# A change to a kernel

A Trainium2 kernel in Tile for eight cores. Each change is traced through the code before it is run; then its result is given, and at the end why.

## The inputs

From the reference program:

~~~python
kernel_name = 'mk_seq_preln_d1_jaxref_r8_60642f'
_drawn_inputs = setup_float32
def setup_float32(seed: int=0):
    np.random.seed(seed)
    _w = jnp.asarray
    def _L0_attn_setup():
        import jax, jax.numpy as jnp
        import numpy as np
        COSINE_SIM_SCALE = 8.0
        LN_EPS = 1e-05
        HEADS = 8
        def _l2norm(t, eps=1e-12):
            return t * jax.lax.rsqrt(jnp.sum(t * t, axis=-1, keepdims=True) + eps)
        key = jax.random.key(0)
        k1, k2, k3 = jax.random.split(key, 3)
        b, n, dim = (2, 256, 128)
        inner = 64
        return {'x': jax.random.normal(k1, (b, n, dim), dtype=jnp.float32), 'ln_w': jnp.ones((dim,), dtype=jnp.float32), 'ln_b': jnp.zeros((dim,), dtype=jnp.float32), 'w_qkv': jax.random.normal(k2, (dim, 3 * inner), dtype=jnp.float32) * 0.02, 'w_out': jax.random.normal(k3, (inner, dim), dtype=jnp.float32) * 0.02}
    _L0_attn_in = _L0_attn_setup()
    def _L0_ffn_setup():
        import jax, jax.numpy as jnp
        import numpy as np
        D, H, O, E, TOPK = (128, 512, 128, 8, 2)
        B, S = (4, 128)
        key = jax.random.key(0)
        ks = jax.random.split(key, 12)
        std = 0.02
        return {'hidden_states': jax.random.normal(ks[0], (B, S, D), dtype=jnp.float32), 'norm_weight': jnp.ones((D,), dtype=jnp.float32), 'router_w': jax.random.normal(ks[1], (E, D), dtype=jnp.float32) * std, 'sw1': jax.random.normal(ks[2], (D, H), dtype=jnp.float32) * (1.0 / np.sqrt(D)), 'sb1': jnp.zeros((H,), dtype=jnp.float32), 'sw2': jax.random.normal(ks[3], (H, O), dtype=jnp.float32) * (1.0 / np.sqrt(H)), 'sb2': jnp.zeros((O,), dtype=jnp.float32), 'ew1': jax.random.normal(ks[4], (E, D, H), dtype=jnp.float32) * (1.0 / np.sqrt(D)), 'eb1': jnp.zeros((E, H), dtype=jnp.float32), 'ew2': jax.random.normal(ks[5], (E, H, O), dtype=jnp.float32) * (1.0 / np.sqrt(H)), 'eb2': jnp.zeros((E, O), dtype=jnp.float32)}
    _L0_ffn_in = _L0_ffn_setup()
    _d = {'L0_attn_x': _L0_attn_in['x'], 'L0_attn_ln_w': _L0_attn_in['ln_w'], 'L0_attn_ln_b': _L0_attn_in['ln_b'], 'L0_attn_w_qkv': _L0_attn_in['w_qkv'], 'L0_attn_w_out': _L0_attn_in['w_out'], 'L0_ffn_norm_weight': _L0_ffn_in['norm_weight'], 'L0_ffn_router_w': _L0_ffn_in['router_w'], 'L0_ffn_sw1': _L0_ffn_in['sw1'], 'L0_ffn_sb1': _L0_ffn_in['sb1'], 'L0_ffn_sw2': _L0_ffn_in['sw2'], 'L0_ffn_sb2': _L0_ffn_in['sb2'], 'L0_ffn_ew1': _L0_ffn_in['ew1'], 'L0_ffn_eb1': _L0_ffn_in['eb1'], 'L0_ffn_ew2': _L0_ffn_in['ew2'], 'L0_ffn_eb2': _L0_ffn_in['eb2']}
    _x0 = _d['L0_attn_x']
    _d['L0_attn_x'] = jax.random.normal(jax.random.fold_in(jax.random.key(0), 1), (32, 256, 128), dtype=_x0.dtype)
    del _x0
    return _d
def setup_float32(seed=0):
    import zlib
    import numpy as np
    out = dict(_drawn_inputs(seed))
    spreads = {'L0_attn_ln_w': (1.0, 0.2),
     'L0_attn_ln_b': (0.0, 0.277),
     'L0_ffn_norm_weight': (1.0, 0.2),
     'L0_ffn_sb1': (0.0, 0.1),
     'L0_ffn_sb2': (0.0, 0.1),
     'L0_ffn_eb1': (0.0, 0.1),
     'L0_ffn_eb2': (0.0, 0.1)}
    factors = {}
    for name, (base, spread) in spreads.items():
        noise = np.random.default_rng([zlib.crc32(name.encode()), seed]).standard_normal(out[name].shape)
        drawn = base * np.exp(spread * noise) if base else spread * noise
        out[name] = jnp.asarray(drawn.astype(out[name].dtype))
    for name, factor in factors.items():
        out[name] = (out[name] * factor).astype(out[name].dtype)
    return out
def setup_inputs():
    return {k: jnp.asarray(v).astype(jnp.bfloat16) for k, v in setup_float32(0).items()}
~~~

## The kernel

This version passes the check below.

~~~python
from concourse import mybir
from concourse.masks import make_identity
ACT = mybir.ActivationFunctionType
ALU = mybir.AluOpType
AX = mybir.AxisListType
F32 = mybir.dt.float32
BF = mybir.dt.bfloat16
def input_shard_spec():
    return {"L0_attn_x": (("core_a", "core_b", "hbm"), None, None)}
def kernel(tc, ins, outs):
    nc = tc.nc
    out = outs[0]
    x_d = ins["L0_attn_x"]
    P, D, H, E, NB = 128, 128, 512, 8, 4
    NE = E + 1
    EPS = 1e-5
    import contextlib
    with contextlib.ExitStack() as st:
        cp = st.enter_context(tc.sbuf_pool(name="const", bufs=1))
        wk = st.enter_context(tc.sbuf_pool(name="work", bufs=4))
        hp = st.enter_context(tc.sbuf_pool(name="hid", bufs=4))
        dp = st.enter_context(tc.tile_pool(name="dram", bufs=2, space=mybir_dram()))
        ps_s = st.enter_context(tc.psum_pool(name="ps_s", bufs=2))
        ps_a = st.enter_context(tc.psum_pool(name="ps_a", bufs=2))
        ps_h = st.enter_context(tc.psum_pool(name="ps_h", bufs=2))
        ps_y = st.enter_context(tc.psum_pool(name="ps_y", bufs=2))
        nc.scalar.preload_act_table_set("natural_log_exp_and_others")
        x_sb = cp.tile([P, NB, 2, D], BF, name="x_sb")
        rows = cp.tile([3 + E, D], BF, name="rows")
        wqkv = cp.tile([D, 192], BF, name="wqkv")
        w1r = cp.tile([D, NE, H], BF, name="w1r")
        w2 = cp.tile([P, NE, 4, D], BF, name="w2")
        wout = cp.tile([P, D], BF, name="wout")
        b1 = cp.tile([1, NE, H], BF, name="b1")
        b2 = cp.tile([P, D], BF, name="b2")
        ident = cp.tile([P, P], BF, name="ident")
        make_identity(nc, ident[:])
        nc.sync.dma_start(out=x_sb[:, 0, :, :], in_=x_d[0, :, :].rearrange("(t p) d -> p t d", p=P))
        for i, n in enumerate(("L0_attn_ln_w", "L0_attn_ln_b", "L0_ffn_norm_weight")):
            nc.scalar.dma_start(out=rows[i:i + 1, :], in_=ins[n][:].unsqueeze(0))
        nc.scalar.dma_start(out=rows[3:, :], in_=ins["L0_ffn_router_w"][:, :])
        nc.scalar.preload_act_table_set("natural_log_exp_and_others")
        nc.sync.dma_start(out=wqkv[:], in_=ins["L0_attn_w_qkv"][:, :])
        nc.sync.dma_start(out=x_sb[:, 1:4, :, :].rearrange("p b t d -> p (b t) d"),
                          in_=x_d[1:4, :, :].rearrange("b (t p) d -> p (b t) d", p=P))
        nc.sync.dma_start(out=w1r[:, 0, :], in_=ins["L0_ffn_sw1"][:, :])
        nc.sync.dma_start(out=b1[:, 0, :], in_=ins["L0_ffn_sb1"][:].unsqueeze(0))
        nc.sync.dma_start(out=b1[:, 1:NE, :], in_=ins["L0_ffn_eb1"][:, :].unsqueeze(0))
        for e in range(0, E, 2):
            nc.sync.dma_start(out=w1r[:, 1 + e:3 + e, :], in_=ins["L0_ffn_ew1"][e:e + 2, :, :].rearrange("e d h -> d e h"))
        nc.gpsimd.memset(wout[:], 0.0)
        nc.gpsimd.memset(b2[:], 0.0)
        nc.sync.dma_start(out=wout[0:64, :], in_=ins["L0_attn_w_out"][:, :])
        nc.sync.dma_start(out=w2[:, 0, :, :], in_=ins["L0_ffn_sw2"][:, :].rearrange("(p c) o -> p c o", c=4))
        for e in range(0, E, 4):
            nc.sync.dma_start(out=w2[:, 1 + e:5 + e, :, :],
                              in_=ins["L0_ffn_ew2"][e:e + 4, :, :].rearrange("e (p c) o -> p e c o", c=4))
        epsc = cp.tile([P, 3], F32, name="epsc")
        nc.gpsimd.memset(epsc[:, 0:1], EPS * EPS)
        nc.gpsimd.memset(epsc[:, 1:2], 1e-12)
        nc.gpsimd.memset(epsc[:, 2:3], 1e-8 * EPS)
        onesd = cp.tile([1, P], BF, name="onesd")
        nc.gpsimd.memset(onesd[:], 1.0 / D)
        qkp, vaug, combp, onp = [], [], [], []
        for i in range(NB):
            qkp.append(cp.tile([P, 2, 2, 8, 32], BF, name=f"qkp{i}"))
            vaug.append(cp.tile([P, 2, 8, 9], BF, name=f"vaug{i}"))
            combp.append(cp.tile([P, 2, P], BF, name=f"combp{i}"))
            onp.append(cp.tile([P, 2, P], BF, name=f"onp{i}"))
        for i in range(NB):
            eng = nc.vector if i == 0 else nc.gpsimd
            eng.memset(qkp[i][:], 0.0)
            eng.memset(qkp[i][:, :, 0, :, 8:9], -1.0)
            eng.memset(qkp[i][:, :, 1, :, 8:9], 1.0)
            eng.memset(vaug[i][:, :, :, 8:9], 1.0)
        nc.sync.dma_start(out=b2[0:E, :], in_=ins["L0_ffn_eb2"][:, :])
        nc.sync.dma_start(out=b2[E:E + 1, :], in_=ins["L0_ffn_sb2"][:].unsqueeze(0))
        for i in range(NB):
            nc.gpsimd.memset(onp[i][:], 0.0)
            nc.gpsimd.memset(combp[i][:], 0.0)
            nc.gpsimd.memset(combp[i][:, :, E:E + 1], 1.0)
        rev = cp.tile([P, E], F32, name="rev")
        for e in range(E):
            nc.gpsimd.memset(rev[:, e:e + 1], float(E - e))
        cols_ps = ps_a.tile([P, 12], BF, name="cols_ps", tag="a")
        nc.tensor.transpose(cols_ps[:, 0:3 + E], rows[:], ident[0:3 + E, 0:3 + E])
        colf = cp.tile([P, 3 + E], F32, name="colf")
        nc.vector.tensor_copy(out=colf[:], in_=cols_ps[:, 0:3 + E])
        lnw, lnb, nw = colf[:, 0:1], colf[:, 1:2], colf[:, 2:3]
        cT = cp.tile([P, P], BF, name="cT")
        nc.vector.tensor_scalar(cT[:], ident[:], -1.0 / D, nw, ALU.add, ALU.mult)
        cTf = cp.tile([P, P], F32, name="cTf")
        nc.vector.tensor_scalar(cTf[:], ident[:], -1.0 / D, nw, ALU.add, ALU.mult)
        rhl = cp.tile([P, 2, E], BF, name="rhl")
        def router():
            rC_ps = ps_a.tile([P, E], F32, name="rC_ps", tag="a")
            nc.tensor.matmul(rC_ps[:], cTf[:], colf[:, 3:3 + E], start=True, stop=True)
            nc.vector.tensor_copy(out=rhl[:, 0, :], in_=rC_ps[:])
            nc.vector.tensor_tensor(rhl[:, 1, :], rC_ps[:], rhl[:, 0, :], ALU.subtract)
        router()
        w1 = cp.tile([D, NE, 4, P], BF, name="w1")
        def prep():
            for e in range(NE):
                ps = ps_h.tile([P, H], F32, name="w1ps", tag="h")
                nc.tensor.matmul(ps[:], cT[:], w1r[:, e, :], start=True, stop=False)
                nc.tensor.matmul(ps[:], onesd[:], b1[:, e, :], start=False, stop=True)
                nc.scalar.copy(w1[:, e, :, :], ps[:].rearrange("d (p c) -> d c p", c=4))
                yield 1.0
        every = cp.tile([P, NB, 8, 2 * D], BF, name="every")
        mine = cp.tile([P, NB, 2, D], BF, name="mine")
        revb = rev[:].unsqueeze(1).to_broadcast([P, 2, E])
        state = [dict() for _ in range(NB)]
        def attn(b):
            s = state[b]
            i = b
            st6 = wk.tile([P, 2, 6], F32, name="st6")
            mv = wk.tile([P, 2, 2], F32, name="mv")
            for t in range(2):
                nc.vector.bn_stats(st6[:, t, :], x_sb[:, b, t, :])
                nc.vector.bn_aggr(mv[:, t, :], st6[:, t, :])
            rs1 = wk.tile([P, 2], F32, name="rs1")
            nc.scalar.activation(rs1[:], mv[:, :, 1], ACT.Ln, bias=epsc[:, 0:1], scale=1.0 + EPS)
            nc.scalar.activation(rs1[:], rs1[:], ACT.Exp, scale=-0.5)
            xn = wk.tile([P, 2, D], BF, name="xn")
            for t in range(2):
                eng = nc.vector if b == 0 else nc.gpsimd
                eng.tensor_scalar(xn[:, t, :], x_sb[:, b, t, :], mv[:, t, 0:1], rs1[:, t:t + 1], ALU.subtract, ALU.mult)
            yield 1.6
            xT_ps = ps_a.tile([P, 2, P], BF, name="xT_ps", tag="a")
            for t in range(2):
                nc.tensor.transpose(xT_ps[:, t, :], xn[:, t, :], ident[:])
            xT = wk.tile([P, 2, P], BF, name="xT")
            nc.vector.tensor_scalar(xT[:], xT_ps[:], lnw, lnb, ALU.mult, ALU.add)
            yield 0.7
            qkv_ps = ps_a.tile([P, 2, 192], F32, name="qkv_ps", tag="a")
            for t in range(2):
                nc.tensor.matmul(qkv_ps[:, t, :], xT[:, t, :], wqkv[:], start=True, stop=True)
            sq = wk.tile([P, 2, P], F32, name="sq")
            nc.scalar.activation(sq[:], qkv_ps[:, :, 0:128], ACT.Square)
            nc.scalar.copy(vaug[i][:, :, :, 0:8], qkv_ps[:, :, 128:192].rearrange("p t (h d) -> p t h d", d=8))
            ss = wk.tile([P, 32], F32, name="ss")
            nc.vector.tensor_reduce(ss[:], sq[:].rearrange("p t (g d) -> p (t g) d", d=8), AX.X, ALU.add)
            nc.scalar.activation(ss[:], ss[:], ACT.Ln, bias=epsc[:, 1:2])
            nc.scalar.activation(ss[:], ss[:], ACT.Exp, scale=-0.5)
            for t in range(2):
                nc.vector.tensor_tensor(
                    qkp[i][:, t, :, :, 0:8].rearrange("p q h d -> p (q h) d"),
                    qkv_ps[:, t, 0:128].rearrange("p (g d) -> p g d", d=8),
                    ss[:, t * 16:(t + 1) * 16].unsqueeze(2).to_broadcast([P, 16, 8]), ALU.mult)
        def attn2(b):
            s = state[b]
            i = b
            qT_ps = ps_a.tile([P, 2, 2, 256], BF, name="qT_ps", tag="a")
            for t in range(2):
                for q in range(2):
                    for g in range(2):
                        nc.tensor.transpose(
                            qT_ps[:, q, g, t * 128:(t + 1) * 128],
                            qkp[i][:, t, q, g * 4:(g + 1) * 4, :].rearrange("p h d -> p (h d)"), ident[:])
            qT = wk.tile([P, 2, 2, 256], BF, name="qT")
            nc.vector.tensor_copy(out=qT[:, :, 0, :], in_=qT_ps[:, :, 0, :])
            nc.scalar.copy(qT[:, :, 1, :], qT_ps[:, :, 1, :])
            yield 1.3
            pT0 = wk.tile([P, 4, 2, 256], BF, name="pT0")
            pT1 = wk.tile([P, 4, 2, 128], BF, name="pT1")
            for r in range(4):
                s0 = ps_s.tile([P, 2, 256], F32, name="s0", tag="s")
                for g in range(2):
                    nc.tensor.matmul(s0[:, g, :], qT[32 * r:32 * r + 32, 1, g, 0:128], qT[32 * r:32 * r + 32, 0, g, :],
                                     start=True, stop=True, tile_position=(32 * r, 0))
                nc.scalar.activation(pT0[:, r, :, :], s0[:], ACT.Exp, scale=8.0)
                yield 0.5
            nc.gpsimd.affine_select(out=pT0[:, :, :, 0:128], in_=pT0[:, :, :, 0:128], pattern=[[0, 8], [1, 128]],
                                    compare_op=ALU.is_ge, fill=0.0, base=0, channel_multiplier=-1)
            for r in range(4):
                s1 = ps_s.tile([P, 2, 128], F32, name="s1", tag="s")
                for g in range(2):
                    nc.tensor.matmul(s1[:, g, :], qT[32 * r:32 * r + 32, 1, g, 128:256], qT[32 * r:32 * r + 32, 0, g, 128:256],
                                     start=True, stop=True, tile_position=(32 * r, 0))
                nc.scalar.activation(pT1[:, r, :, :], s1[:], ACT.Exp, scale=8.0)
                yield 0.3
            nc.gpsimd.affine_select(out=pT1[:], in_=pT1[:], pattern=[[0, 8], [1, 128]],
                                    compare_op=ALU.is_ge, fill=0.0, base=0, channel_multiplier=-1)
            yield 1.2
            o_ps = ps_a.tile([P, 2, 8, 9], F32, name="o_ps", tag="a")
            for r in range(4):
                for g in range(2):
                    h = g * 4 + r
                    nc.tensor.matmul(o_ps[:, 0, h, :], pT0[:, r, g, 0:128], vaug[i][:, 0, h, :], start=True, stop=True)
                    nc.tensor.matmul(o_ps[:, 1, h, :], pT0[:, r, g, 128:256], vaug[i][:, 0, h, :], start=True, stop=False)
                    nc.tensor.matmul(o_ps[:, 1, h, :], pT1[:, r, g, :], vaug[i][:, 1, h, :], start=False, stop=True)
            rec = wk.tile([P, 2, 8], F32, name="rec")
            nc.vector.reciprocal(rec[:], o_ps[:, :, :, 8])
            nc.vector.tensor_tensor(onp[i][:, :, 0:64].rearrange("p t (h d) -> p t h d", d=8), o_ps[:, :, :, 0:8],
                                    rec[:].unsqueeze(3).to_broadcast([P, 2, 8, 8]), ALU.mult)
            yield 1.3
            oT_ps = ps_a.tile([P, 2, P], BF, name="oT_ps", tag="a")
            for t in range(2):
                nc.tensor.transpose(oT_ps[:, t, :], onp[i][:, t, :], ident[:])
            oT = wk.tile([P, 2, P], BF, name="oT")
            nc.vector.tensor_copy(out=oT[:], in_=oT_ps[:])
            yield 0.7
            pr = ps_a.tile([P, 2, D], F32, name="pr", tag="a")
            for t in range(2):
                nc.tensor.matmul(pr[:, t, :], oT[:, t, :], wout[:], start=True, stop=True)
            x1 = cp.tile([P, 2, D], F32, name=f"x1_{b}")
            nc.vector.tensor_tensor(x1[:], pr[:], x_sb[:, b, :, :], ALU.add)
            s["x1"] = x1
            st6 = wk.tile([P, 2, 6], F32, name="st6b")
            mv = wk.tile([P, 2, 2], F32, name="mvb")
            for t in range(2):
                nc.vector.bn_stats(st6[:, t, :], x1[:, t, :])
                nc.vector.bn_aggr(mv[:, t, :], st6[:, t, :])
            rs2 = wk.tile([P, 2], F32, name="rs2")
            nc.scalar.activation(rs2[:], mv[:, :, 1], ACT.Ln, bias=epsc[:, 2:3], scale=1.0 + 1e-8)
            nc.scalar.activation(rs2[:], rs2[:], ACT.Exp, scale=-0.5)
            cc = wk.tile([P, 2], F32, name="cc")
            nc.vector.scalar_tensor_tensor(cc[:], mv[:, :, 0], -1.0, rs2[:], ALU.mult, ALU.mult)
            nc.vector.tensor_scalar(cc[:], cc[:], 1.0, None, ALU.add)
            vf = wk.tile([P, 2, D], F32, name="vf")
            vhl = wk.tile([P, 2, 2, D], BF, name="vhl")
            for t in range(2):
                nc.vector.tensor_scalar(vhl[:, 0, t, :], x1[:, t, :], rs2[:, t:t + 1], cc[:, t:t + 1], ALU.mult, ALU.add)
                nc.gpsimd.tensor_scalar(vf[:, t, :], x1[:, t, :], rs2[:, t:t + 1], cc[:, t:t + 1], ALU.mult, ALU.add)
            nc.gpsimd.tensor_tensor(vhl[:, 1, :, :], vf[:], vhl[:, 0, :, :], ALU.subtract)
            yield 2.5
            vT = wk.tile([P, 2, 256], BF, name="vT")
            for q in range(2):
                vT_ps = ps_a.tile([P, 2, P], BF, name="vT_ps", tag="a")
                for t in range(2):
                    nc.tensor.transpose(vT_ps[:, t, :], vhl[:, q, t, :], ident[:])
                nc.vector.tensor_copy(out=vT[:, q, :], in_=vT_ps[:].rearrange("p t f -> p (t f)"))
            s["vT"] = vT
            yield 0.7
            lg = ps_a.tile([P, 2, E], F32, name="lg", tag="a")
            for t in range(2):
                hi = vT[:, 0, t * 128:(t + 1) * 128]
                lo = vT[:, 1, t * 128:(t + 1) * 128]
                nc.tensor.matmul(lg[:, t, :], hi, rhl[:, 0, :], start=True, stop=False)
                nc.tensor.matmul(lg[:, t, :], hi, rhl[:, 1, :], start=False, stop=False)
                nc.tensor.matmul(lg[:, t, :], lo, rhl[:, 0, :], start=False, stop=True)
            p = wk.tile([P, 2, E], F32, name="p")
            nc.scalar.activation(p[:], lg[:], ACT.Exp, scale=-1.0)
            nc.vector.tensor_scalar(p[:], p[:], 1.0, None, ALU.add)
            nc.vector.reciprocal(p[:], p[:])
            def first_max(src, nm):
                m = wk.tile([P, 2], F32, name="m" + nm)
                nc.vector.tensor_reduce(m[:], src[:], AX.X, ALU.max)
                eq = wk.tile([P, 2, E], F32, name="eq" + nm)
                nc.vector.tensor_tensor(eq[:], src[:], m[:].unsqueeze(2).to_broadcast([P, 2, E]), ALU.is_equal)
                nc.vector.tensor_tensor(eq[:], eq[:], revb, ALU.mult)
                rm = wk.tile([P, 2], F32, name="rm" + nm)
                nc.vector.tensor_reduce(rm[:], eq[:], AX.X, ALU.max)
                f = wk.tile([P, 2, E], F32, name="f" + nm)
                nc.vector.tensor_tensor(f[:], eq[:], rm[:].unsqueeze(2).to_broadcast([P, 2, E]), ALU.is_equal)
                return m, f
            m1, f1 = first_max(p, "1")
            p2 = wk.tile([P, 2, E], F32, name="p2")
            nc.vector.scalar_tensor_tensor(p2[:], f1[:], -2.0, p[:], ALU.mult, ALU.add)
            m2, f2 = first_max(p2, "2")
            nc.vector.tensor_tensor(f1[:], f1[:], f2[:], ALU.add)
            nc.vector.tensor_tensor(f1[:], f1[:], p[:], ALU.mult)
            nc.vector.scalar_tensor_tensor(m1[:], m1[:], 1e-6, m2[:], ALU.add, ALU.add)
            nc.vector.reciprocal(m1[:], m1[:])
            comb = wk.tile([P, 2, E], F32, name="comb")
            nc.vector.tensor_tensor(comb[:], f1[:], m1[:].unsqueeze(2).to_broadcast([P, 2, E]), ALU.mult)
            nc.vector.tensor_copy(out=combp[i][:, :, 0:E], in_=comb[:])
            s["comb"] = comb
            yield 4.0
            cT_ps = ps_a.tile([P, 2, P], BF, name="cT_ps", tag="a")
            for t in range(2):
                nc.tensor.transpose(cT_ps[:, t, :], combp[i][:, t, :], ident[:])
            combT = wk.tile([P, 2, P], BF, name="combT")
            nc.vector.tensor_copy(out=combT[:], in_=cT_ps[:])
            s["combT"] = combT
            if b in LATE:
                return
            cd = dp.tile([E, 256], BF, name="cd")
            nc.sync.dma_start(out=cd[:, :], in_=combT[0:E, :, :].rearrange("e t p -> e (t p)"))
            cB = wk.tile([P, E, 256], BF, name="cB")
            nc.sync.dma_start(out=cB[:].rearrange("p e f -> p (e f)"), in_=cd[:, :].rearrange("e f -> (e f)").partition_broadcast(P))
            xe = wk.tile([P, E, 256], BF, name="xe")
            for e in range(0, E, 2):
                nc.gpsimd.tensor_tensor(xe[:, e:e + 2, :], cB[:, e:e + 2, :],
                                        vT[:, 0, :].unsqueeze(1).to_broadcast([P, 2, 256]), ALU.mult)
            s["xe"] = xe
        cnt = [0]
        def ffn(b):
            s = state[b]
            late = b in LATE
            acc = cp.tile([P, 2, D], F32, name=f"acc_{b}") if late else None
            steps = [(e, c2) for e in range(NE) for c2 in range(2)]
            hq = []
            yy = {}
            if not late:
                y = ps_y.tile([P, 2, D], F32, name="y")
                for e in range(NE):
                    yy[e] = y
            def layer1(e, c2):
                rhs = s["vT"][:, 0, :] if late or e == 0 else s["xe"][:, e - 1, :]
                hps = ps_h.tile([P, 2, 256], F32, name="hps", tag="h")
                for k in range(2):
                    nc.tensor.matmul(hps[:, k, :], w1[:, e, 2 * c2 + k, :], rhs, start=True, stop=True)
                h = hp.tile([P, 2, 256], BF, name="h")
                cnt[0] += 1
                if cnt[0] % 5 in (1, 3):
                    nc.vector.tensor_scalar(h[:], hps[:], 0.0, None, ALU.max)
                else:
                    nc.scalar.activation(h[:], hps[:], ACT.Relu)
                return h
            def layer2(e, c2, h):
                if late and c2 == 0:
                    yy[e] = ps_y.tile([P, 2, D], F32, name="y")
                y = yy[e]
                lastc = (late or e == NE - 1) and c2 == 1
                for k in range(2):
                    for t in range(2):
                        nc.tensor.matmul(y[:, t, :], h[:, k, t * 128:(t + 1) * 128], w2[:, e, 2 * c2 + k, :],
                                         start=(t == 0 and k == 0 and c2 == 0 and (late or e == 0)),
                                         stop=lastc and k == 1 and (late), skip_group_check=True)
                if late and c2 == 1:
                    if e == 0:
                        nc.vector.tensor_tensor(acc[:], y[:], s["x1"][:], ALU.add)
                    else:
                        for t in range(2):
                            nc.vector.scalar_tensor_tensor(acc[:, t, :], y[:, t, :], s["comb"][:, t, e - 1:e], acc[:, t, :],
                                                           ALU.mult, ALU.add)
            for n, (e, c2) in enumerate(steps):
                hq.append((e, c2, layer1(e, c2)))
                if len(hq) > 2:
                    layer2(*hq.pop(0))
                yield 0.5
            for q in hq:
                layer2(*q)
            if late:
                y = ps_y.tile([P, 2, D], F32, name="y")
            for t in range(2):
                nc.tensor.matmul(y[:, t, :], s["combT"][:, t, :], b2[:], start=(late and t == 0), stop=True, skip_group_check=True)
            nc.vector.tensor_tensor(mine[:, b, :, :], y[:], acc[:] if late else s["x1"][:], ALU.add)
            yield 0.5
        def merge(*gens):
            live = list(gens)
            while live:
                for g in list(live):
                    try:
                        next(g)
                    except StopIteration:
                        live.remove(g)
        LATE = (0,)
        merge(attn(0), attn(1))
        merge(attn(2), attn(3))
        merge(attn2(0), attn2(1), prep())
        merge(attn2(2), attn2(3))
        with tc.collective(replica_groups=[list(range(8))], shared_outs=[every[:]], sems=NB) as cc:
            for b in range(NB):
                merge(ffn(b))
                cc.remote_dma_broadcast_einops(every[:, b, :, :], mine[:, b, :, :].rearrange("p t d -> p (t d)"), remote_sem=cc.sems[b],
                                               repeat="R p f -> S p R f")
            for b in range(NB):
                cc.wait_inc(cc.sems[b], 16, acquire=[every[:, b, :, :]])
        for b in range(NB):
            for k in range(2):
                eng = nc.sync if k else nc.scalar
                eng.dma_start(out=out[:, :, :].rearrange("(r b) (t p) d -> b t p r d", b=NB, p=P)[b, k, :, :, :],
                              in_=every[:, b, :, :].rearrange("p r (t d) -> p t r d", d=D)[:, k, :, :])
def mybir_dram():
    import concourse.bass as bass
    return bass.MemoryType.DRAM
~~~

## The check

Each version is built for the chip and then run in the instruction-level simulator with its race detector on. The run must end, and the outputs must be finite and agree with the reference within bounds. A version can fail by a data race, a semaphore race, a deadlock, NaN or inf, wrong values, a read of memory that it has not written, or a refusal by the build. The simulator fills memory that was never written with NaN and refuses most reads of bytes that still belong to an earlier tile. Tile gives a tile its slot at its first write; tiles of one tag take their slots in the order in which the code first writes them, while other ready work may be reordered; a deadlock over slots is found when the kernel is built. The race detector takes semaphore waits and drains, with what follows from them, as order. Queue order serves between TensorE's matmuls and transposes, except in the row-tile case below; on another engine it does not order a compute instruction's write after an earlier compute instruction's read, whatever the distance. It also counts as data races, when nothing orders them, two engines on one PSUM bank and 32-partition quadrant, reads included; two matmuls from different row tiles of one tiling mode into one bank and quadrant; and two Pool instructions in which different Q7 cores both read or both write the same 16 partitions, the cores being counted from each operand's start partition. A wait on an engine's compute instruction covers its earlier compute instructions. Most reads of SBUF or PSUM bytes last written under another tensor's name are refused, padding included.

## Change 1, to the kernel above

~~~diff
--- before.py
+++ after.py
@@ -1,4 +1,5 @@
 from concourse import mybir
+import concourse.bass as bass
 from concourse.masks import make_identity
 ACT = mybir.ActivationFunctionType
 ALU = mybir.AluOpType
@@ -14,19 +15,20 @@
     P, D, H, E, NB = 128, 128, 512, 8, 4
     NE = E + 1
     EPS = 1e-5
+    LATE = (0,)
     import contextlib
     with contextlib.ExitStack() as st:
         cp = st.enter_context(tc.sbuf_pool(name="const", bufs=1))
         wk = st.enter_context(tc.sbuf_pool(name="work", bufs=4))
         hp = st.enter_context(tc.sbuf_pool(name="hid", bufs=4))
-        dp = st.enter_context(tc.tile_pool(name="dram", bufs=2, space=mybir_dram()))
+        dp = st.enter_context(tc.tile_pool(name="dram", bufs=4, space=bass.MemoryType.DRAM))
         ps_s = st.enter_context(tc.psum_pool(name="ps_s", bufs=2))
-        ps_a = st.enter_context(tc.psum_pool(name="ps_a", bufs=2))
+        ps_a = [st.enter_context(tc.psum_pool(name=f"ps_a{i}", bufs=1)) for i in range(2)]
         ps_h = st.enter_context(tc.psum_pool(name="ps_h", bufs=2))
         ps_y = st.enter_context(tc.psum_pool(name="ps_y", bufs=2))
-        nc.scalar.preload_act_table_set("natural_log_exp_and_others")
         x_sb = cp.tile([P, NB, 2, D], BF, name="x_sb")
-        rows = cp.tile([3 + E, D], BF, name="rows")
+        rowa = cp.tile([2, D], BF, name="rowa")
+        rowb = cp.tile([1 + E, D], BF, name="rowb")
         wqkv = cp.tile([D, 192], BF, name="wqkv")
         w1r = cp.tile([D, NE, H], BF, name="w1r")
         w2 = cp.tile([P, NE, 4, D], BF, name="w2")
@@ -36,16 +38,17 @@
         ident = cp.tile([P, P], BF, name="ident")
         make_identity(nc, ident[:])
         nc.sync.dma_start(out=x_sb[:, 0, :, :], in_=x_d[0, :, :].rearrange("(t p) d -> p t d", p=P))
-        for i, n in enumerate(("L0_attn_ln_w", "L0_attn_ln_b", "L0_ffn_norm_weight")):
-            nc.scalar.dma_start(out=rows[i:i + 1, :], in_=ins[n][:].unsqueeze(0))
-        nc.scalar.dma_start(out=rows[3:, :], in_=ins["L0_ffn_router_w"][:, :])
+        nc.scalar.dma_start(out=rowa[0:1, :], in_=ins["L0_attn_ln_w"][:].unsqueeze(0))
+        nc.scalar.dma_start(out=rowa[1:2, :], in_=ins["L0_attn_ln_b"][:].unsqueeze(0))
         nc.scalar.preload_act_table_set("natural_log_exp_and_others")
         nc.sync.dma_start(out=wqkv[:], in_=ins["L0_attn_w_qkv"][:, :])
         nc.sync.dma_start(out=x_sb[:, 1:4, :, :].rearrange("p b t d -> p (b t) d"),
                           in_=x_d[1:4, :, :].rearrange("b (t p) d -> p (b t) d", p=P))
+        nc.sync.dma_start(out=rowb[E:E + 1, :], in_=ins["L0_ffn_norm_weight"][:].unsqueeze(0))
         nc.sync.dma_start(out=w1r[:, 0, :], in_=ins["L0_ffn_sw1"][:, :])
         nc.sync.dma_start(out=b1[:, 0, :], in_=ins["L0_ffn_sb1"][:].unsqueeze(0))
         nc.sync.dma_start(out=b1[:, 1:NE, :], in_=ins["L0_ffn_eb1"][:, :].unsqueeze(0))
+        nc.sync.dma_start(out=rowb[0:E, :], in_=ins["L0_ffn_router_w"][:, :])
         for e in range(0, E, 2):
             nc.sync.dma_start(out=w1r[:, 1 + e:3 + e, :], in_=ins["L0_ffn_ew1"][e:e + 2, :, :].rearrange("e d h -> d e h"))
         nc.gpsimd.memset(wout[:], 0.0)
@@ -55,64 +58,69 @@
         for e in range(0, E, 4):
             nc.sync.dma_start(out=w2[:, 1 + e:5 + e, :, :],
                               in_=ins["L0_ffn_ew2"][e:e + 4, :, :].rearrange("e (p c) o -> p e c o", c=4))
+        nc.sync.dma_start(out=b2[0:E, :], in_=ins["L0_ffn_eb2"][:, :])
+        nc.sync.dma_start(out=b2[E:E + 1, :], in_=ins["L0_ffn_sb2"][:].unsqueeze(0))
         epsc = cp.tile([P, 3], F32, name="epsc")
         nc.gpsimd.memset(epsc[:, 0:1], EPS * EPS)
         nc.gpsimd.memset(epsc[:, 1:2], 1e-12)
         nc.gpsimd.memset(epsc[:, 2:3], 1e-8 * EPS)
         onesd = cp.tile([1, P], BF, name="onesd")
         nc.gpsimd.memset(onesd[:], 1.0 / D)
-        qkp, vaug, combp, onp = [], [], [], []
+        qkp, vaug, combp, onp, p16, m16 = [], [], [], [], [], []
         for i in range(NB):
             qkp.append(cp.tile([P, 2, 2, 8, 32], BF, name=f"qkp{i}"))
             vaug.append(cp.tile([P, 2, 8, 9], BF, name=f"vaug{i}"))
             combp.append(cp.tile([P, 2, P], BF, name=f"combp{i}"))
             onp.append(cp.tile([P, 2, P], BF, name=f"onp{i}"))
+            p16.append(cp.tile([P, 2, 16], F32, name=f"p16{i}"))
+            m16.append(cp.tile([P, 2, 8], F32, name=f"m16{i}"))
         for i in range(NB):
-            eng = nc.vector if i == 0 else nc.gpsimd
+            eng = nc.vector if i < 2 else nc.gpsimd
             eng.memset(qkp[i][:], 0.0)
             eng.memset(qkp[i][:, :, 0, :, 8:9], -1.0)
             eng.memset(qkp[i][:, :, 1, :, 8:9], 1.0)
             eng.memset(vaug[i][:, :, :, 8:9], 1.0)
-        nc.sync.dma_start(out=b2[0:E, :], in_=ins["L0_ffn_eb2"][:, :])
-        nc.sync.dma_start(out=b2[E:E + 1, :], in_=ins["L0_ffn_sb2"][:].unsqueeze(0))
         for i in range(NB):
             nc.gpsimd.memset(onp[i][:], 0.0)
+            nc.gpsimd.memset(p16[i][:], 0.0)
+            nc.gpsimd.memset(m16[i][:], 0.0)
             nc.gpsimd.memset(combp[i][:], 0.0)
             nc.gpsimd.memset(combp[i][:, :, E:E + 1], 1.0)
-        rev = cp.tile([P, E], F32, name="rev")
-        for e in range(E):
-            nc.gpsimd.memset(rev[:, e:e + 1], float(E - e))
-        cols_ps = ps_a.tile([P, 12], BF, name="cols_ps", tag="a")
-        nc.tensor.transpose(cols_ps[:, 0:3 + E], rows[:], ident[0:3 + E, 0:3 + E])
-        colf = cp.tile([P, 3 + E], F32, name="colf")
-        nc.vector.tensor_copy(out=colf[:], in_=cols_ps[:, 0:3 + E])
-        lnw, lnb, nw = colf[:, 0:1], colf[:, 1:2], colf[:, 2:3]
+        lncol = cp.tile([P, 2], F32, name="lncol")
+        nrcol = cp.tile([P, 1 + E], F32, name="nrcol")
         cT = cp.tile([P, P], BF, name="cT")
-        nc.vector.tensor_scalar(cT[:], ident[:], -1.0 / D, nw, ALU.add, ALU.mult)
         cTf = cp.tile([P, P], F32, name="cTf")
-        nc.vector.tensor_scalar(cTf[:], ident[:], -1.0 / D, nw, ALU.add, ALU.mult)
         rhl = cp.tile([P, 2, E], BF, name="rhl")
+        w1 = cp.tile([D, NE, 4, P], BF, name="w1")
+        def lnvec():
+            ps = ps_a[1].tile([P, 2], BF, name="lnps", tag="a")
+            nc.tensor.transpose(ps[:], rowa[:], ident[0:2, 0:2])
+            nc.vector.tensor_copy(out=lncol[:], in_=ps[:])
+        def centre():
+            ps = ps_h.tile([P, 10], BF, name="nrps", tag="h")
+            nc.tensor.transpose(ps[:, 0:1 + E], rowb[:], ident[0:1 + E, 0:1 + E])
+            nc.vector.tensor_copy(out=nrcol[:], in_=ps[:, 0:1 + E])
+            nc.vector.tensor_scalar(cT[:], ident[:], -1.0 / D, nrcol[:, E:E + 1], ALU.add, ALU.mult)
         def router():
-            rC_ps = ps_a.tile([P, E], F32, name="rC_ps", tag="a")
-            nc.tensor.matmul(rC_ps[:], cTf[:], colf[:, 3:3 + E], start=True, stop=True)
-            nc.vector.tensor_copy(out=rhl[:, 0, :], in_=rC_ps[:])
-            nc.vector.tensor_tensor(rhl[:, 1, :], rC_ps[:], rhl[:, 0, :], ALU.subtract)
-        router()
-        w1 = cp.tile([D, NE, 4, P], BF, name="w1")
-        def prep():
-            for e in range(NE):
-                ps = ps_h.tile([P, H], F32, name="w1ps", tag="h")
-                nc.tensor.matmul(ps[:], cT[:], w1r[:, e, :], start=True, stop=False)
-                nc.tensor.matmul(ps[:], onesd[:], b1[:, e, :], start=False, stop=True)
-                nc.scalar.copy(w1[:, e, :, :], ps[:].rearrange("d (p c) -> d c p", c=4))
-                yield 1.0
+            nc.vector.tensor_scalar(cTf[:], ident[:], -1.0 / D, nrcol[:, E:E + 1], ALU.add, ALU.mult)
+            ps = ps_h.tile([P, E], F32, name="rC_ps", tag="h")
+            nc.tensor.matmul(ps[:], cTf[:], nrcol[:, 0:E], start=True, stop=True)
+            nc.vector.tensor_copy(out=rhl[:, 0, :], in_=ps[:])
+            nc.vector.tensor_tensor(rhl[:, 1, :], ps[:], rhl[:, 0, :], ALU.subtract)
+        def prep(e, eng):
+            ps = ps_h.tile([P, H], F32, name="w1ps", tag="h")
+            nc.tensor.matmul(ps[:], cT[:], w1r[:, e, :], start=True, stop=False)
+            nc.tensor.matmul(ps[:], onesd[:], b1[:, e, :], start=False, stop=True)
+            src = ps[:].rearrange("d (p c) -> d c p", c=4)
+            if eng == "v":
+                nc.vector.tensor_copy(out=w1[:, e, :, :], in_=src)
+            else:
+                nc.scalar.copy(w1[:, e, :, :], src)
         every = cp.tile([P, NB, 8, 2 * D], BF, name="every")
         mine = cp.tile([P, NB, 2, D], BF, name="mine")
-        revb = rev[:].unsqueeze(1).to_broadcast([P, 2, E])
         state = [dict() for _ in range(NB)]
-        def attn(b):
-            s = state[b]
-            i = b
+        def attn1(b):
+            pa = ps_a[b % 2]
             st6 = wk.tile([P, 2, 6], F32, name="st6")
             mv = wk.tile([P, 2, 2], F32, name="mv")
             for t in range(2):
@@ -123,44 +131,40 @@
             nc.scalar.activation(rs1[:], rs1[:], ACT.Exp, scale=-0.5)
             xn = wk.tile([P, 2, D], BF, name="xn")
             for t in range(2):
-                eng = nc.vector if b == 0 else nc.gpsimd
-                eng.tensor_scalar(xn[:, t, :], x_sb[:, b, t, :], mv[:, t, 0:1], rs1[:, t:t + 1], ALU.subtract, ALU.mult)
-            yield 1.6
-            xT_ps = ps_a.tile([P, 2, P], BF, name="xT_ps", tag="a")
+                nc.vector.tensor_scalar(xn[:, t, :], x_sb[:, b, t, :], mv[:, t, 0:1], rs1[:, t:t + 1], ALU.subtract, ALU.mult)
+            xT_ps = pa.tile([P, 2, P], BF, name="xT_ps", tag="a")
             for t in range(2):
                 nc.tensor.transpose(xT_ps[:, t, :], xn[:, t, :], ident[:])
             xT = wk.tile([P, 2, P], BF, name="xT")
-            nc.vector.tensor_scalar(xT[:], xT_ps[:], lnw, lnb, ALU.mult, ALU.add)
-            yield 0.7
-            qkv_ps = ps_a.tile([P, 2, 192], F32, name="qkv_ps", tag="a")
+            nc.vector.tensor_scalar(xT[:], xT_ps[:], lncol[:, 0:1], lncol[:, 1:2], ALU.mult, ALU.add)
+            qkv_ps = pa.tile([P, 2, 192], F32, name="qkv_ps", tag="a")
             for t in range(2):
                 nc.tensor.matmul(qkv_ps[:, t, :], xT[:, t, :], wqkv[:], start=True, stop=True)
             sq = wk.tile([P, 2, P], F32, name="sq")
             nc.scalar.activation(sq[:], qkv_ps[:, :, 0:128], ACT.Square)
-            nc.scalar.copy(vaug[i][:, :, :, 0:8], qkv_ps[:, :, 128:192].rearrange("p t (h d) -> p t h d", d=8))
+            nc.scalar.copy(vaug[b][:, :, :, 0:8], qkv_ps[:, :, 128:192].rearrange("p t (h d) -> p t h d", d=8))
             ss = wk.tile([P, 32], F32, name="ss")
             nc.vector.tensor_reduce(ss[:], sq[:].rearrange("p t (g d) -> p (t g) d", d=8), AX.X, ALU.add)
-            nc.scalar.activation(ss[:], ss[:], ACT.Ln, bias=epsc[:, 1:2])
-            nc.scalar.activation(ss[:], ss[:], ACT.Exp, scale=-0.5)
+            rk = wk.tile([P, 32], F32, name="rk")
+            nc.scalar.activation(rk[:], ss[:], ACT.Ln, bias=epsc[:, 1:2])
+            nc.scalar.activation(rk[:], rk[:], ACT.Exp, scale=-0.5)
             for t in range(2):
                 nc.vector.tensor_tensor(
-                    qkp[i][:, t, :, :, 0:8].rearrange("p q h d -> p (q h) d"),
+                    qkp[b][:, t, :, :, 0:8].rearrange("p q h d -> p (q h) d"),
                     qkv_ps[:, t, 0:128].rearrange("p (g d) -> p g d", d=8),
-                    ss[:, t * 16:(t + 1) * 16].unsqueeze(2).to_broadcast([P, 16, 8]), ALU.mult)
+                    rk[:, t * 16:(t + 1) * 16].unsqueeze(2).to_broadcast([P, 16, 8]), ALU.mult)
         def attn2(b):
             s = state[b]
-            i = b
-            qT_ps = ps_a.tile([P, 2, 2, 256], BF, name="qT_ps", tag="a")
-            for t in range(2):
+            pa = ps_a[b % 2]
+            qT_ps = pa.tile([P, 2, 2, 256], BF, name="qT_ps", tag="a")
+            qT = wk.tile([P, 2, 2, 256], BF, name="qT")
+            for g in range(2):
                 for q in range(2):
-                    for g in range(2):
+                    for t in range(2):
                         nc.tensor.transpose(
                             qT_ps[:, q, g, t * 128:(t + 1) * 128],
-                            qkp[i][:, t, q, g * 4:(g + 1) * 4, :].rearrange("p h d -> p (h d)"), ident[:])
-            qT = wk.tile([P, 2, 2, 256], BF, name="qT")
-            nc.vector.tensor_copy(out=qT[:, :, 0, :], in_=qT_ps[:, :, 0, :])
-            nc.scalar.copy(qT[:, :, 1, :], qT_ps[:, :, 1, :])
-            yield 1.3
+                            qkp[b][:, t, q, g * 4:(g + 1) * 4, :].rearrange("p h d -> p (h d)"), ident[:])
+            nc.vector.tensor_copy(out=qT[:], in_=qT_ps[:])
             pT0 = wk.tile([P, 4, 2, 256], BF, name="pT0")
             pT1 = wk.tile([P, 4, 2, 128], BF, name="pT1")
             for r in range(4):
@@ -169,38 +173,36 @@
                     nc.tensor.matmul(s0[:, g, :], qT[32 * r:32 * r + 32, 1, g, 0:128], qT[32 * r:32 * r + 32, 0, g, :],
                                      start=True, stop=True, tile_position=(32 * r, 0))
                 nc.scalar.activation(pT0[:, r, :, :], s0[:], ACT.Exp, scale=8.0)
-                yield 0.5
-            nc.gpsimd.affine_select(out=pT0[:, :, :, 0:128], in_=pT0[:, :, :, 0:128], pattern=[[0, 8], [1, 128]],
-                                    compare_op=ALU.is_ge, fill=0.0, base=0, channel_multiplier=-1)
+                if r % 2:
+                    nc.gpsimd.affine_select(out=pT0[:, r - 1:r + 1, :, 0:128], in_=pT0[:, r - 1:r + 1, :, 0:128],
+                                            pattern=[[0, 4], [1, 128]],
+                                            compare_op=ALU.is_ge, fill=0.0, base=0, channel_multiplier=-1)
             for r in range(4):
                 s1 = ps_s.tile([P, 2, 128], F32, name="s1", tag="s")
                 for g in range(2):
                     nc.tensor.matmul(s1[:, g, :], qT[32 * r:32 * r + 32, 1, g, 128:256], qT[32 * r:32 * r + 32, 0, g, 128:256],
                                      start=True, stop=True, tile_position=(32 * r, 0))
                 nc.scalar.activation(pT1[:, r, :, :], s1[:], ACT.Exp, scale=8.0)
-                yield 0.3
-            nc.gpsimd.affine_select(out=pT1[:], in_=pT1[:], pattern=[[0, 8], [1, 128]],
-                                    compare_op=ALU.is_ge, fill=0.0, base=0, channel_multiplier=-1)
-            yield 1.2
-            o_ps = ps_a.tile([P, 2, 8, 9], F32, name="o_ps", tag="a")
+                if r % 2:
+                    nc.gpsimd.affine_select(out=pT1[:, r - 1:r + 1, :, :], in_=pT1[:, r - 1:r + 1, :, :], pattern=[[0, 4], [1, 128]],
+                                            compare_op=ALU.is_ge, fill=0.0, base=0, channel_multiplier=-1)
+            o_ps = pa.tile([P, 2, 8, 9], F32, name="o_ps", tag="a")
             for r in range(4):
                 for g in range(2):
                     h = g * 4 + r
-                    nc.tensor.matmul(o_ps[:, 0, h, :], pT0[:, r, g, 0:128], vaug[i][:, 0, h, :], start=True, stop=True)
-                    nc.tensor.matmul(o_ps[:, 1, h, :], pT0[:, r, g, 128:256], vaug[i][:, 0, h, :], start=True, stop=False)
-                    nc.tensor.matmul(o_ps[:, 1, h, :], pT1[:, r, g, :], vaug[i][:, 1, h, :], start=False, stop=True)
+                    nc.tensor.matmul(o_ps[:, 0, h, :], pT0[:, r, g, 0:128], vaug[b][:, 0, h, :], start=True, stop=True)
+                    nc.tensor.matmul(o_ps[:, 1, h, :], pT0[:, r, g, 128:256], vaug[b][:, 0, h, :], start=True, stop=False)
+                    nc.tensor.matmul(o_ps[:, 1, h, :], pT1[:, r, g, :], vaug[b][:, 1, h, :], start=False, stop=True)
             rec = wk.tile([P, 2, 8], F32, name="rec")
             nc.vector.reciprocal(rec[:], o_ps[:, :, :, 8])
-            nc.vector.tensor_tensor(onp[i][:, :, 0:64].rearrange("p t (h d) -> p t h d", d=8), o_ps[:, :, :, 0:8],
+            nc.vector.tensor_tensor(onp[b][:, :, 0:64].rearrange("p t (h d) -> p t h d", d=8), o_ps[:, :, :, 0:8],
                                     rec[:].unsqueeze(3).to_broadcast([P, 2, 8, 8]), ALU.mult)
-            yield 1.3
-            oT_ps = ps_a.tile([P, 2, P], BF, name="oT_ps", tag="a")
-            for t in range(2):
-                nc.tensor.transpose(oT_ps[:, t, :], onp[i][:, t, :], ident[:])
+            oT_ps = pa.tile([P, 2, P], BF, name="oT_ps", tag="a")
+            for t in range(2):
+                nc.tensor.transpose(oT_ps[:, t, :], onp[b][:, t, :], ident[:])
             oT = wk.tile([P, 2, P], BF, name="oT")
             nc.vector.tensor_copy(out=oT[:], in_=oT_ps[:])
-            yield 0.7
-            pr = ps_a.tile([P, 2, D], F32, name="pr", tag="a")
+            pr = pa.tile([P, 2, D], F32, name="pr", tag="a")
             for t in range(2):
                 nc.tensor.matmul(pr[:, t, :], oT[:, t, :], wout[:], start=True, stop=True)
             x1 = cp.tile([P, 2, D], F32, name=f"x1_{b}")
@@ -211,65 +213,59 @@
             for t in range(2):
                 nc.vector.bn_stats(st6[:, t, :], x1[:, t, :])
                 nc.vector.bn_aggr(mv[:, t, :], st6[:, t, :])
+            ln2 = wk.tile([P, 2], F32, name="ln2")
+            nc.scalar.activation(ln2[:], mv[:, :, 1], ACT.Ln, bias=epsc[:, 2:3], scale=1.0 + 1e-8)
+            sd = wk.tile([P, 2], F32, name="sd")
+            nc.scalar.activation(sd[:], ln2[:], ACT.Exp, scale=0.5)
             rs2 = wk.tile([P, 2], F32, name="rs2")
-            nc.scalar.activation(rs2[:], mv[:, :, 1], ACT.Ln, bias=epsc[:, 2:3], scale=1.0 + 1e-8)
-            nc.scalar.activation(rs2[:], rs2[:], ACT.Exp, scale=-0.5)
-            cc = wk.tile([P, 2], F32, name="cc")
-            nc.vector.scalar_tensor_tensor(cc[:], mv[:, :, 0], -1.0, rs2[:], ALU.mult, ALU.mult)
-            nc.vector.tensor_scalar(cc[:], cc[:], 1.0, None, ALU.add)
+            nc.scalar.activation(rs2[:], ln2[:], ACT.Exp, scale=-0.5)
+            nc.vector.tensor_tensor(sd[:], mv[:, :, 0], sd[:], ALU.subtract)
             vf = wk.tile([P, 2, D], F32, name="vf")
             vhl = wk.tile([P, 2, 2, D], BF, name="vhl")
             for t in range(2):
-                nc.vector.tensor_scalar(vhl[:, 0, t, :], x1[:, t, :], rs2[:, t:t + 1], cc[:, t:t + 1], ALU.mult, ALU.add)
-                nc.gpsimd.tensor_scalar(vf[:, t, :], x1[:, t, :], rs2[:, t:t + 1], cc[:, t:t + 1], ALU.mult, ALU.add)
+                nc.vector.tensor_scalar(vhl[:, 0, t, :], x1[:, t, :], sd[:, t:t + 1], rs2[:, t:t + 1], ALU.subtract, ALU.mult)
+                nc.gpsimd.tensor_scalar(vf[:, t, :], x1[:, t, :], sd[:, t:t + 1], rs2[:, t:t + 1], ALU.subtract, ALU.mult)
             nc.gpsimd.tensor_tensor(vhl[:, 1, :, :], vf[:], vhl[:, 0, :, :], ALU.subtract)
-            yield 2.5
             vT = wk.tile([P, 2, 256], BF, name="vT")
+            vT_ps = pa.tile([P, 2, 2, P], BF, name="vT_ps", tag="a")
             for q in range(2):
-                vT_ps = ps_a.tile([P, 2, P], BF, name="vT_ps", tag="a")
                 for t in range(2):
-                    nc.tensor.transpose(vT_ps[:, t, :], vhl[:, q, t, :], ident[:])
-                nc.vector.tensor_copy(out=vT[:, q, :], in_=vT_ps[:].rearrange("p t f -> p (t f)"))
+                    nc.tensor.transpose(vT_ps[:, q, t, :], vhl[:, q, t, :], ident[:])
+                nc.vector.tensor_copy(out=vT[:, q, :], in_=vT_ps[:, q, :, :].rearrange("p t f -> p (t f)"))
             s["vT"] = vT
-            yield 0.7
-            lg = ps_a.tile([P, 2, E], F32, name="lg", tag="a")
+            lg = pa.tile([P, 2, E], F32, name="lg", tag="a")
             for t in range(2):
                 hi = vT[:, 0, t * 128:(t + 1) * 128]
                 lo = vT[:, 1, t * 128:(t + 1) * 128]
                 nc.tensor.matmul(lg[:, t, :], hi, rhl[:, 0, :], start=True, stop=False)
                 nc.tensor.matmul(lg[:, t, :], hi, rhl[:, 1, :], start=False, stop=False)
                 nc.tensor.matmul(lg[:, t, :], lo, rhl[:, 0, :], start=False, stop=True)
-            p = wk.tile([P, 2, E], F32, name="p")
-            nc.scalar.activation(p[:], lg[:], ACT.Exp, scale=-1.0)
-            nc.vector.tensor_scalar(p[:], p[:], 1.0, None, ALU.add)
-            nc.vector.reciprocal(p[:], p[:])
-            def first_max(src, nm):
-                m = wk.tile([P, 2], F32, name="m" + nm)
-                nc.vector.tensor_reduce(m[:], src[:], AX.X, ALU.max)
-                eq = wk.tile([P, 2, E], F32, name="eq" + nm)
-                nc.vector.tensor_tensor(eq[:], src[:], m[:].unsqueeze(2).to_broadcast([P, 2, E]), ALU.is_equal)
-                nc.vector.tensor_tensor(eq[:], eq[:], revb, ALU.mult)
-                rm = wk.tile([P, 2], F32, name="rm" + nm)
-                nc.vector.tensor_reduce(rm[:], eq[:], AX.X, ALU.max)
-                f = wk.tile([P, 2, E], F32, name="f" + nm)
-                nc.vector.tensor_tensor(f[:], eq[:], rm[:].unsqueeze(2).to_broadcast([P, 2, E]), ALU.is_equal)
-                return m, f
-            m1, f1 = first_max(p, "1")
-            p2 = wk.tile([P, 2, E], F32, name="p2")
-            nc.vector.scalar_tensor_tensor(p2[:], f1[:], -2.0, p[:], ALU.mult, ALU.add)
-            m2, f2 = first_max(p2, "2")
-            nc.vector.tensor_tensor(f1[:], f1[:], f2[:], ALU.add)
-            nc.vector.tensor_tensor(f1[:], f1[:], p[:], ALU.mult)
-            nc.vector.scalar_tensor_tensor(m1[:], m1[:], 1e-6, m2[:], ALU.add, ALU.add)
-            nc.vector.reciprocal(m1[:], m1[:])
+            ex = wk.tile([P, 2, E], F32, name="ex")
+            nc.scalar.activation(ex[:], lg[:], ACT.Exp, scale=-1.0)
+            nc.vector.tensor_scalar(ex[:], ex[:], 1.0, None, ALU.add)
+            p = p16[b]
+            nc.vector.reciprocal(p[:, :, 0:E], ex[:])
+            top = wk.tile([P, 2, 8], F32, name="top")
+            for t in range(2):
+                nc.vector.max(top[:, t, :], p[:, t, 0:E])
+            m2 = m16[b]
+            nc.vector.tensor_copy(out=m2[:, :, 0:2], in_=top[:, :, 0:2])
+            rest = wk.tile([P, 2, 16], F32, name="rest")
+            for t in range(2):
+                nc.vector.match_replace(rest[:, t, :], m2[:, t, :], p[:, t, :], 0.0)
+            den = wk.tile([P, 2], F32, name="den")
+            nc.vector.scalar_tensor_tensor(den[:], top[:, :, 0], 1e-6, top[:, :, 1], ALU.add, ALU.add)
+            nc.vector.reciprocal(den[:], den[:])
+            sel = wk.tile([P, 2, E], F32, name="sel")
+            nc.vector.tensor_tensor(sel[:], p[:, :, 0:E], rest[:, :, 0:E], ALU.subtract)
             comb = wk.tile([P, 2, E], F32, name="comb")
-            nc.vector.tensor_tensor(comb[:], f1[:], m1[:].unsqueeze(2).to_broadcast([P, 2, E]), ALU.mult)
-            nc.vector.tensor_copy(out=combp[i][:, :, 0:E], in_=comb[:])
+            nc.vector.tensor_tensor(combp[b][:, :, 0:E], sel[:], den[:].unsqueeze(2).to_broadcast([P, 2, E]), ALU.mult)
+            if b in LATE:
+                nc.vector.tensor_tensor(comb[:], sel[:], den[:].unsqueeze(2).to_broadcast([P, 2, E]), ALU.mult)
             s["comb"] = comb
-            yield 4.0
-            cT_ps = ps_a.tile([P, 2, P], BF, name="cT_ps", tag="a")
-            for t in range(2):
-                nc.tensor.transpose(cT_ps[:, t, :], combp[i][:, t, :], ident[:])
+            cT_ps = pa.tile([P, 2, P], BF, name="cT_ps", tag="a")
+            for t in range(2):
+                nc.tensor.transpose(cT_ps[:, t, :], combp[b][:, t, :], ident[:])
             combT = wk.tile([P, 2, P], BF, name="combT")
             nc.vector.tensor_copy(out=combT[:], in_=cT_ps[:])
             s["combT"] = combT
@@ -303,7 +299,7 @@
                     nc.tensor.matmul(hps[:, k, :], w1[:, e, 2 * c2 + k, :], rhs, start=True, stop=True)
                 h = hp.tile([P, 2, 256], BF, name="h")
                 cnt[0] += 1
-                if cnt[0] % 5 in (1, 3):
+                if cnt[0] % 2:
                     nc.vector.tensor_scalar(h[:], hps[:], 0.0, None, ALU.max)
                 else:
                     nc.scalar.activation(h[:], hps[:], ACT.Relu)
@@ -329,7 +325,6 @@
                 hq.append((e, c2, layer1(e, c2)))
                 if len(hq) > 2:
                     layer2(*hq.pop(0))
-                yield 0.5
             for q in hq:
                 layer2(*q)
             if late:
@@ -337,25 +332,25 @@
             for t in range(2):
                 nc.tensor.matmul(y[:, t, :], s["combT"][:, t, :], b2[:], start=(late and t == 0), stop=True, skip_group_check=True)
             nc.vector.tensor_tensor(mine[:, b, :, :], y[:], acc[:] if late else s["x1"][:], ALU.add)
-            yield 0.5
-        def merge(*gens):
-            live = list(gens)
-            while live:
-                for g in list(live):
-                    try:
-                        next(g)
-                    except StopIteration:
-                        live.remove(g)
-        LATE = (0,)
-        merge(attn(0), attn(1))
-        merge(attn(2), attn(3))
-        merge(attn2(0), attn2(1), prep())
-        merge(attn2(2), attn2(3))
+        lnvec()
+        attn1(0)
+        attn1(1)
+        attn1(2)
+        attn1(3)
+        attn2(0)
+        attn2(1)
+        centre()
+        for e in range(NE):
+            prep(e, "vs"[e % 2])
+            if e == 0:
+                router()
+        attn2(2)
+        attn2(3)
         with tc.collective(replica_groups=[list(range(8))], shared_outs=[every[:]], sems=NB) as cc:
             for b in range(NB):
-                merge(ffn(b))
-                cc.remote_dma_broadcast_einops(every[:, b, :, :], mine[:, b, :, :].rearrange("p t d -> p (t d)"), remote_sem=cc.sems[b],
-                                               repeat="R p f -> S p R f")
+                ffn(b)
+                cc.remote_dma_broadcast_einops(every[:, b, :, :], mine[:, b, :, :].rearrange("p t d -> p (t d)"),
+                                               remote_sem=cc.sems[b], repeat="R p f -> S p R f")
             for b in range(NB):
                 cc.wait_inc(cc.sems[b], 16, acquire=[every[:, b, :, :]])
         for b in range(NB):
@@ -363,6 +358,3 @@
                 eng = nc.sync if k else nc.scalar
                 eng.dma_start(out=out[:, :, :].rearrange("(r b) (t p) d -> b t p r d", b=NB, p=P)[b, k, :, :, :],
                               in_=every[:, b, :, :].rearrange("p r (t d) -> p t r d", d=D)[:, k, :, :])
-def mybir_dram():
-    import concourse.bass as bass
-    return bass.MemoryType.DRAM
~~~

### Trace

1. The diff, hunk by hunk.
 - Imports and `LATE = (0,)` move up. The DRAM pool goes from 2 to 4 bufs. `ps_a` becomes two one-slot pools. The first table preload is dropped.
 - `rows` splits into `rowa` [2, D] and `rowb` [9, D], with the router rows at 0..7 and the norm weight at row 8.
 - The `b2` loads move earlier. `p16` and `m16` are added for four batches, and their memsets go to Pool. `rev` is removed.
 - `colf` splits into `lncol` and `nrcol`. The inline `cT`, `cTf` and `router()` work moves into `lnvec`, `centre` and `router`, and `prep` takes one expert per call.
 - `attn` becomes `attn1`, with `rk` added. `attn2` loses its yields, its masks are split by row pair, `sd`/`ln2` replace `cc`, `vT_ps` takes both halves, and the top-2 choice goes through `max` and `match_replace`.
 - `ffn` loses its yields and its relu split alternates. `merge` is gone, and a straight call list replaces it.

2. PSUM space. `ps_s` takes 2 banks, the two `ps_a` pools 1 each, `ps_h` 2 and `ps_y` 2. That is 8 of 8. The largest new tile, `vT_ps` [P, 2, 2, P] in bf16, is 4 x 128 x 2 = 1024 bytes, and `qT_ps` is 2048 bytes. Each fits one bank.

3. Can one slot per `ps_a` pool deadlock? In batch 0 the chain is `xT_ps`, `qkv_ps`, then `qT_ps`, `o_ps`, `oT_ps`, `pr`, `vT_ps`, `lg`, `cT_ps`. Each tile's last reader needs nothing from the next one of its tag. `qkv_ps` is last read by the `qkp[b]` multiply, which needs only `rk`. Batch 2 enters pool 0 with `attn1(2)`, before `attn2(0)`, and its `qkv_ps` is released by `qkp[2]`, a const tile. `lnps` comes first in pool 1 and is released by the `lncol` copy. No cycle appears among the PSUM slots.

4. The transposes. `lnvec` gives [128, 2]. `centre` writes `ps[:, 0:1 + E]`, 9 bf16 columns, and by the Trainium skill's PSUM page an odd count zeroes the half-word after the last element. That is column 9 of the 10-column tile, and the copy reads 0:9 only. `nrcol[:, E:E + 1]` is column 8, the norm weight in `rowb[E:E + 1, :]`. `nrcol[:, 0:E]` is the router. The indices agree.

5. `vT_ps`: the copy of q=0 and the transposes of q=1 share a bank. Both are accesses to one tile, and Tile serializes a same-bank pair of two engines within a tensor. The second pair of transposes clears bits but not data, and nothing accumulates there. This closes.

6. The normalisation. `sd` = exp(0.5·ln v), `rs2` = exp(-0.5·ln v), then `sd` = mean - sd. The result (x1 - mean + sd)·rs2 is (x1 - mean)·rs2 + 1, which is the old x1·rs2 + (1 - mean·rs2). It is the same up to rounding.

7. The top-2. `top` holds the 8 sorted values and `m2[:, :, 0:2]` takes two of them, the other six being 0 from the `m16` memset. `p16` columns 8..15 are 0. `match_replace` sets the two maxima to 0.0, and the six zeros match padding, also replaced by 0. `sel` = p - rest leaves p at the two chosen places and 0 elsewhere. `den` = top0 + 1e-6 + top1 is as before. The sigmoid values are positive, so none of the eight probabilities matches a zero. All operands are SBUF fp32 starting at partition 0.

8. `comb` is written only for b in LATE, that is b = 0. `s["comb"]` is read only under `late and c2 == 1`, so the unwritten copies for 1..3 are never read.

9. The call order matters now, because the functions are no longer generators. Every `yield` in `attn2` is deleted, so `attn2(0)` emits its whole body at the call. The list is `lnvec()`, `attn1(0)`..`attn1(3)`, `attn2(0)`, `attn2(1)`, `centre()`, then the loop with `prep(0, "v")` and, after e == 0, `router()`. Which tiles do the late functions write? `centre` writes `nrcol` and `cT`. `router` writes `cTf` and `rhl`. `prep` writes `w1`.

10. Who reads those before? `w1` is read only in `ffn`, after all nine preps. `cT` is read in `prep`, after `centre`. `cTf` and `nrcol` are read in `router`. `rhl` is read in `attn2`:
 `nc.tensor.matmul(lg[:, t, :], hi, rhl[:, 0, :], start=True, stop=False)`
 and then `rhl[:, 1, :]` and `rhl[:, 0, :]` again. Its only writers are in `router`:
 `nc.vector.tensor_copy(out=rhl[:, 0, :], in_=ps[:])` and the `tensor_tensor` into `rhl[:, 1, :]`.

11. By hand: `attn2(0)` issues t=0 and t=1, six matmuls reading `rhl`, with no write to `rhl` traced so far. `attn2(1)` issues six more. Then `router` writes `rhl`. `attn2(2)` and `attn2(3)` read it correctly. The earlier version called `router()` inline before `attn`, and this diff removes that call.

12. Could dependency tracking put `router` ahead of the reads? Dependencies come from the access history in the traced order. For a read with no earlier write there is no RAW edge, and the later write gets a WAR edge behind the twelve reads. So the reorder that would rescue the values is forbidden. No memset, DMA or other line fills `rhl`. The tile is declared by `rhl = cp.tile([P, 2, E], BF, name="rhl")` and gets its slot only at its first write, so the reads come before the tile even has one.

13. What shows first? The matmul operand is memory never written under that name. If it were let through, the NaN fill would reach `lg`, `ex` and batch 0's output. A refusal of the read itself comes before that. A build-time complaint about slots is possible, since the slot comes with a write that sits behind the reads, but the printed lines do not show it.

14. The remaining places. `rk`, `ln2` and `sd` are written before they are read. The split `affine_select` covers rows r-1..r with 2 x 2 = 4 blocks of 128, matching `[[0, 4], [1, 128]]`, and runs after both exps. The collective and its semaphore count of 16 are untouched. `cd` serves three batches.

15. Weighing: the arithmetic and the slots hold. The one fault is certain on every schedule: `attn2(0)` and `attn2(1)` read `rhl` before `router()` writes it. The forecast is a read of unwritten memory, with NaN or a slot deadlock as less likely ways for the same fault to be reported.

Verdict before the run: it reads memory that it has not written, or goes out of bounds (chance of passing: 3 in 100).

### Result

The version read memory that it had not written, or went out of bounds.

~~~text
concourse.bass_interp.WorkerFailure: Worker process crashed during simulation: 1 (exit code 1), 2 (exit code 1), 3 (exit code 1), 4 (exit code 1), 5 (exit code 1), 6 (exit code 1), 7 (exit code 1), 8 (exit code 1)
Worker 1 raised RuntimeError: Attempt to read data for sbuf tensor rhl_227 (id: 46) accessed memory that's uninitialized
(The other workers' errors are in this exception's `raised`, and on stderr.)
~~~

## Trying a fix

Steps 10 and 11 found it: the message's `rhl_227` is `rhl`, uninitialized on workers 1 to 8 because `router()` is called after `attn2(1)`. The repair must write `rhl` before `attn2(0)`, and `router()` needs `nrcol`, so `centre()` moves too; `w1` already precedes its readers.

~~~diff
--- before.py
+++ after.py
@@ -338,11 +338,10 @@
         attn1(2)
         attn1(3)
+        centre()
+        router()
         attn2(0)
         attn2(1)
-        centre()
         for e in range(NE):
             prep(e, "vs"[e % 2])
-            if e == 0:
-                router()
         attn2(2)
         attn2(3)
~~~

`centre()` now writes `nrcol`, `router()` writes both halves of `rhl`, and only then do the `lg` matmuls read them. `nrps` and `rC_ps` take the two `ps_h` slots and end with Vector reads that need no later tile, so PSUM stays at 8 banks without a cycle. What remains is a fault hidden behind the first, in `match_replace` over `p16` and `m16` or in the never-written `comb` tiles; both look sound, so a pass is likely. Chance of passing: 86 in 100.

The patched version passed the check.

One correction to the text before the diff: all eight workers crashed, but only worker 1's message is printed, so the uninitialized read of `rhl` on the other seven is inferred from the shared code. The run confirms the order: with `rhl` written first, everything else of change 1 passes, so no second fault was hidden; it was not run on a chip. The patch cures the fault. It gives up the late place of `centre()` and `router()`, which now stand ahead of `attn2(0)` in the traced order. By the code, both calls could also stand before `attn1(0)`; no run tested that place.

## Why change 1 failed

The deciding rule is the check's own: memory must be written before it is read. Tile takes its dependencies from the accesses in traced order, so it cannot supply a write that the code issues only after the reads. Before the change, `router()` was called inline ahead of every attention call, and that place alone protected the `lg` matmuls.

By the code, a chip would be harmed too (not run). The logits of batches 0 and 1 would be computed from whatever bytes SBUF held there, giving wrong routing.

The trace in hindsight. The forecast was right, and by the true cause. Steps 10 to 12 decided it, and their count of twelve early reads holds.

The end of step 12, "the reads come before the tile even has one", rests on the check's line that Tile gives a tile its slot at its first write. The failure came from a worker during simulation, so the build had completed. That also settles step 13's doubt about a slot complaint, and its NaN alternative: the read itself was refused first. The patched version keeps the top-2, `vT_ps` and one-slot PSUM code that steps 3 to 8 closed, and it passed.

To carry over. When inline setup becomes functions called from a reordered list, and generators become plain calls, find the writer of each shared constant tile and confirm that its call stands before the first call that reads the tile.
